# A change to a kernel

A Trainium2 kernel in raw Bass. Each change is traced through the code before it is run; then its result is given, and at the end why.

## The inputs

From the reference program:

~~~python
kernel_name = 'mk_gnn_preln_d4_gnn_r16_18b6f2'
~~~

The reference program's inputs, by name, type and shape:

~~~text
x: float32 [3125, 128]
src: int32 [100000]
dst: int32 [100000]
edge_attr_16: float32 [100000, 16]
edge_type_8: int32 [100000]
edge_weight: float32 [100000]
L0_gnn_W: float32 [128, 128]
L0_gnn_att_src: float32 [8, 16]
L0_gnn_att_dst: float32 [8, 16]
L0_gnn_bias: float32 [128]
L0_gnn_gamma: float32 [128]
L0_gnn_beta: float32 [128]
L1_gnn_comp1: float32 [8, 8]
L1_gnn_V1: float32 [8, 128, 128]
L1_gnn_bias1: float32 [128]
L1_gnn_comp2: float32 [8, 8]
L1_gnn_V2: float32 [8, 128, 128]
L1_gnn_bias2: float32 [128]
L2_gnn_Wq: float32 [128, 512]
L2_gnn_bq: float32 [512]
L2_gnn_Wk: float32 [128, 512]
L2_gnn_bk: float32 [512]
L2_gnn_Wv: float32 [128, 512]
L2_gnn_bv: float32 [512]
L2_gnn_Wskip: float32 [128, 128]
L2_gnn_bskip: float32 [128]
L2_gnn_Wbeta: float32 [384]
L2_gnn_gn_weight: float32 [128]
L2_gnn_gn_bias: float32 [128]
L2_gnn_gn_mean_scale: float32 [128]
L3_gnn_ee_w1: float32 [16, 128]
L3_gnn_ee_b1: float32 [128]
L3_gnn_ee_g1: float32 [128]
L3_gnn_ee_bb1: float32 [128]
L3_gnn_ee_w2: float32 [128, 128]
L3_gnn_ee_b2: float32 [128]
L3_gnn_mlp_w1: float32 [128, 128]
L3_gnn_mlp_b1: float32 [128]
L3_gnn_mlp_g1: float32 [128]
L3_gnn_mlp_bb1: float32 [128]
L3_gnn_mlp_w2: float32 [128, 128]
L3_gnn_mlp_b2: float32 [128]
L3_gnn_mlp_g2: float32 [128]
L3_gnn_mlp_bb2: float32 [128]
~~~

## The kernel

This version passes the check below. Parts that the changes do not touch are left out, as marked.

~~~python
from contextlib import ExitStack
import concourse.bass as bass
from concourse import mybir
F32 = mybir.dt.float32
I32 = mybir.dt.int32
ALU = mybir.AluOpType
ACT = mybir.ActivationFunctionType
AX_X = mybir.AxisListType.X
P = 128
N = 3125
E = 100000
D = 128
NT = -(-N // P)
NLAST = N - (NT - 1) * P
NP = NT * P
# ... lines 16 to 18 left out
K = 2 * SS
# ... lines 20 to 22 left out
assert ST + NT - 1 <= SS and SS == 4 * JB and SETS % NQ == 0
# ... lines 24 to 32 left out
PR = PC * PB
assert NB + TN - 1 <= PR and PR % 4 == 0
FAR, FLOOR = 2.0 ** 60, 2.0 ** 58
NW = NT * D
ARENA = 30720
def build(nc, t, out):
    ctx = ExitStack()
    with ctx:
# ... lines 41 to 43 left out
        def sem(name):
            stage_sems.append(nc.alloc_semaphore(name=name))
            return stage_sems[-1]
# ... lines 47 to 52 left out
        X = sb("X", [P, NW])
        H = sb("H", [P, NW])
        HT = sb("HT", [P, NP])
# ... lines 56 to 65 left out
        att = sb("att", [P, K * 8])
# ... lines 67 to 72 left out
        A = sb("arena", [P, ARENA])
        PS = ctx.enter_context(nc.psum_tensor("PS", [P, 4096], F32))
# ... lines 75 to 98 left out
        def bc_mid(ap, n):
            return ap.unsqueeze(1).to_broadcast([ap.shape[0], n, ap.shape[1]])
        def bcast_load(eng, dst, src):
            return eng.dma_start(dst, src.partition_broadcast(P))
        def load_tiles(eng, row, at, top):
            _, values = nc.values_load_multi_w_load_instructions(row[0:1, bass.ds(at, 4)], engines=[eng], min_val=0, max_val=top,
# ... lines 105 to 118 left out
        def stage_norm(name, table=False, then=None):
            s_cen, s_sq, s_var, s_std, s_h, s_t = (sem(name + x) for x in ("_cen", "_sq", "_var", "_std", "_h", "_t"))
            s_e, s_o, s_te = sem(name + "_e"), sem(name + "_o"), sem(name + "_te")
# ... lines 122 to 124 left out
            with nc.Block() as block:
                if table:
                    @block.sync
                    def _(sp):
                        sp.dma_start(es, edge_sum).then_inc(s_e, 16)
                        rows = tab_h.rearrange("(t p) f -> p t f", p=P)
                        for g, (a, b) in enumerate(GROUPS):
                            sp.wait_ge(s_h, g + 1)
                            sp.dma_start(rows[:, a:b, :], v3(H[:, a * D:b * D])).then_inc(s_o, 16)
                        sp.wait_ge(s_o, 112)
# ... lines 135 to 142 left out
                def _(dve):
                    ch = Chain(name + "_c", dve)
                    ch(dve.tensor_reduce(mu, v3(X[:]), AX_X, ALU.add))
# ... lines 146 to 149 left out
                    for g, (a, b) in enumerate(GROUPS):
                        dve.wait_ge(s_sq, g + 1)
                        ins = dve.tensor_reduce(var[:, a:b], v3(sq[:, a * D:b * D]), AX_X, ALU.add)
# ... lines 153 to 168 left out
                def _(act):
# ... lines 170 to 176 left out
                    if not table:
                        for g, (a, b) in enumerate(GROUPS):
                            act.wait_ge(s_t, g + 1)
                            nc.scalar.copy(HT[:, a * P:b * P], PS[:, a * P:b * P]).then_inc(s_te, 1)
# ... lines 181 to 211 left out
        def stage_begin():
# ... lines 213 to 241 left out
            assert o + 2 * NW <= 30464
            ad = A[:, 30464:30464 + NT * 8]
            with nc.Block() as block:
# ... lines 245 to 273 left out
                def _(pool):
# ... lines 275 to 292 left out
                    nc.gpsimd.tensor_tensor(v3(dsts), tab[:, :, 0:D], bc_mid(adb, NT), ALU.mult).then_inc(s_ad, 1)
                @block.scalar
                def _(act):
# ... lines 296 to 300 left out
                    for g, (a, b) in enumerate(GROUPS):
                        act.wait_ge(s_t, g + 1)
                        nc.scalar.copy(HT[:, a * P:b * P], PS[:, a * P:b * P]).then_inc(s_te, 1)
                    for g, (a, b) in enumerate(GROUPS):
                        act.wait_ge(s_mm, g + 1)
                        nc.scalar.copy(tab[:, a:b, 0:D], v3(PS[:, a * D:b * D])).then_inc(s_ev, 1)
                @block.vector
                def _(dve):
# ... lines 309 to 334 left out
                    ch(dve.tensor_reduce(mu, v3(X[:]), AX_X, ALU.add))
# ... lines 336 to 339 left out
                    for g, (a, b) in enumerate(GROUPS):
                        dve.wait_ge(s_sq, g + 1)
                        ins = dve.tensor_reduce(lvar[:, a:b], v3(sq[:, a * D:b * D]), AX_X, ALU.add)
# ... lines 343 to 361 left out
                    ch(dve.tensor_tensor(v3(srcs), tab[:, :, 0:D], bc_mid(asb, NT), ALU.mult))
                    dve.tensor_reduce(tab[:, :, D:D + 8], srcs.rearrange("p (t h c) -> p t h c", t=NT, c=16), AX_X,
# ... lines 364 to 371 left out
                    ch(dve.tensor_reduce(ad.rearrange("p (t h) -> p t h", h=8),
                                         dsts.rearrange("p (t h c) -> p t h c", t=NT, c=16), AX_X, ALU.add))
                @block.tensor
                def _(pe):
# ... lines 376 to 380 left out
                    project_tiles(pe, HT, w, s_mm, s_te)
# ... lines 382 to 392 left out
        def gather_sets(pool, name, table, idx, G, width, idx_now, full, frees):
# ... lines 394 to 397 left out
            def two_rounds(i, last):
                for r in range(2):
                    for q in range(NQ):
                        for f, per in frees:
# ... lines 402 to 405 left out
                            pool.sem_inc(s_dummy, 1)
# ... lines 407 to 409 left out
                        if q == 0:
                            pool.wait_ge(s_ix, i * 2 + r + 1)
                            pool.sem_inc(s_dummy, 1)
# ... lines 413 to 419 left out
            assert rounds % 2 == 0
# ... lines 421 to 423 left out
        def each_set(eng, step, between=()):
            at = 0
            for part in tuple(between) + (None,):
                with eng.Fori(at, at + 2 if part else SETS // NQ - 1) as i:
                    for q in range(NQ):
                        step(i, q, i * NQ + q, NQ)
                if part:
                    part()
                    at += 2
# ... lines 433 to 435 left out
        def after(i, q, n=1):
            return i + (q + n) // NQ, (q + n) % NQ, i * NQ + (q + n)
        def stage_aggregate(name, acc, chunks, heads=0, spill=None, width=D, table=None, idx=None,
                            edge_w=None):
            W = sum(chunks)
            o = acc[1]
            ACC = A[:, acc[0]:acc[0] + NT * W]
# ... lines 443 to 446 left out
            Y = [A[:, o + 8 * W * i:o + 8 * W * (i + 1)] for i in range(2)] if heads or edge_w is not None else None
            o += 16 * W if Y else 0
# ... lines 449 to 453 left out
            assert o + 128 <= ARENA, (name, o)
            RG = 4 if len(chunks) == 2 or edge_w is not None else 8
# ... lines 456 to 464 left out
            with nc.Block() as block:
# ... lines 466 to 485 left out
                if heads:
                    @block.gpsimd
                    def _(pool):
                        pool.sem_inc(y_done, CR)
                        with pool.Fori(0, SETS // NQ) as i:
                            for q in range(NQ):
# ... lines 492 to 494 left out
                                y3 = Y[q % 2].rearrange("p (k f) -> p k f", f=W)
                                g3 = G[:, q * 8 * width:(q + 1) * 8 * width].rearrange("p (k f) -> p k f", f=width)
                                p3 = att[:, bass.ds(s * (8 * heads), 8 * heads)].rearrange("p (k h) -> p k h", h=heads)
# ... lines 498 to 516 left out
                def _(act):
                    if heads == 4:
                        act.sem_inc(ya_done, CR)
                        with act.Fori(0, SETS // NQ) as i:
                            for q in range(NQ):
# ... lines 522 to 524 left out
                                act.sem_inc(s_dd, 1)
                                y3 = Y[q % 2].rearrange("p (k f) -> p k f", f=W)
                                for k in range(8):
                                    for h in (2, 3):
                                        o = 258 + (h - 2) * D
                                        ins = nc.scalar.activation(
                                            y3[:, k, o:o + D], G[:, (q * 8 + k) * width:(q * 8 + k) * width + D],
                                            ACT.Copy, scale=att[:, bass.ds(s * 32 + (k * 4 + h), 1)])
                                ins.then_inc(ya_done, 1)
                    if edge_w is not None:
                        act.sem_inc(r_done, CR)
                        with act.Fori(0, SETS // NQ) as i:
                            for q in range(NQ):
# ... lines 538 to 540 left out
                                act.sem_inc(s_dd, 1)
                                y3 = Y[q % 2].rearrange("p (k f) -> p k f", f=W)
# ... lines 543 to 553 left out
                def _(pe):
                    pe.sem_inc(sum_done, CR)
                    if edge_w is not None:
                        pe.sem_inc(z_done, CR)
# ... lines 558 to 565 left out
                    def step(i, q, s, more):
# ... lines 567 to 577 left out
                        for u in range(4):
                            ss = s * 4 + u
                            pe.wait_ge(add_done, ss * 2 + (2 - 2 * RG + CR))
                            for c, wc in enumerate(chunks):
                                b, at = region(q * 4 + u, c), sum(chunks[:c])
                                for g in range(2):
                                    k = 2 * u + g
                                    rhs = (Y[q % 2][:, k * W + at:k * W + at + wc] if Y else
# ... lines 586 to 594 left out
                def _(dve):
                    ch = Chain(name + "_c0", dve)
                    ch(dve.memset(ACC, 0.0))
                    if edge_w is not None:
                        ch(dve.memset(GE[0:32, :], 1.0))
                        for y in Y:
                            ch(dve.memset(y.rearrange("p (k f) -> p k f", f=W)[:, :, 2 * D:2 * D + 1], 1.0))
                        dve.sem_inc(s_ones, 1)
                    dve.sem_inc(add_done, CR)
                    def prepare(i, q, s, load=lambda: None):
                        dve.wait_ge(sum_done, s * 4 + (4 - 8 + CR))
                        if heads:
                            nc.vector.tensor_tensor(v3(M[q % 2]), bc_mid(iota_row[:], 8),
# ... lines 608 to 620 left out
                    def add_up(q, s, tiles):
                        for u, n in enumerate(tiles):
                            ss = s * 4 + u
                            dve.wait_ge(sum_done, ss + 1 + CR)
                            if heads == 8:
                                dve.wait_ge(add_done, ss * 2 + CR)
                                a = ACC[:, bass.ds(n * W, W)]
                                b = region(q * 4 + u, 0)
                                nc.vector.tensor_tensor(a, a, PS[:, b:b + W], ALU.add).then_inc(add_done, 2)
                                continue
                            for v in range(2):
                                dve.wait_ge(add_done, ss * 2 + (v - 1 + CR))
                                lo, hi = ((0, W // 2), (W // 2, W))[v]
                                b = region(q * 4 + u, v if lead == 2 else 0) + (0 if lead == 2 else lo)
                                a = ACC[:, bass.ds(n * W + lo, hi - lo)]
# ... lines 636 to 647 left out
        def stage_gat(ad, aside):
            LAG, RG = 8, 12
            CH = SETS // 4
            RS, W = 6, 136
# ... lines 652 to 657 left out
            ACC = A[:, o + 6144:o + 6144 + NT * W]
            o += 6144 + NT * W
            assert o <= 24576
            Y = [att[:, 1088 * i:1088 * (i + 1)].rearrange("p (k h c) -> p k h c", k=8, h=8) for i in range(2)]
            E = [HT[:, 2560 + 256 * i:2816 + 256 * i] for i in range(2)]
            EX = [att[:, 2560 + 256 * i:2816 + 256 * i] for i in range(2)]
            XS, SC, DX = (att[:, 3072 + 256 * i:3328 + 256 * i] for i in range(3))
            RST = att[:, 3840:4097]
            KEY = [att[:, 4104 + 128 * i:4232 + 128 * i] for i in range(2)]
            FM, LM = att[:, 4360:4488], att[:, 4488:4616]
            pq, f8 = att[:, 4616:4620], att[:, 4624:4632]
            e1 = [att[:, 4640 + 64 * i:4704 + 64 * i] for i in range(2)]
            o = 4768
            T33, L33, R33 = (att[0:2, o + 136 * i:o + 136 * i + 132] for i in range(3))
            o += 408
            F32_, LB, RB, PV, QV = (att[0:2, o + 128 * i:o + 128 * (i + 1)] for i in range(5))
            o += 640
            OH, BD = att[0:2, o:o + 128], att[0:2, o + 128:o + 136]
            mx, dd, fx = (att[0:2, o + 136 + 4 * i:o + 140 + 4 * i] for i in range(3))
            delta = att[0:2, o + 148:o + 150]
            r0 = att[0:2, o + 152:o + 152 + CH]
            assert o + 200 <= 6656
            kf, kl, cont = (HT[0:2, K * i:K * (i + 1)] for i in range(3))
# ... lines 681 to 695 left out
            with nc.Block() as block:
# ... lines 697 to 735 left out
                def _(act):
                    def onehots(s):
# ... lines 738 to 740 left out
                        nc.scalar.activation(MT[s % 2], DB[s % 2], ACT.Abs, bias=pidx[:, 0:1], scale=-1.0
                                             ).then_inc(s_ab, 1)
                        act.wait_ge(s_ab, s + 1)
                        nc.scalar.activation(MT[s % 2], MT[s % 2], ACT.Relu, bias=ones[:, 0:1], scale=-1.0
                                             ).then_inc(mt_done, 1)
                    def copy_weights(s):
# ... lines 747 to 750 left out
                        nc.scalar.copy(Y[s % 2][:, :, :, 16], w).then_inc(copy_done, 1)
                    onehots(0)
                    for s in range(SETS + LAG):
# ... lines 754 to 758 left out
                        if b == 0:
# ... lines 760 to 762 left out
                            nc.scalar.copy(XS, B7[:, 128:384]).then_inc(x_done, 1)
# ... lines 764 to 773 left out
                def _(dve):
# ... lines 775 to 796 left out
                    def masks(c):
# ... lines 798 to 800 left out
                        ch(dve.tensor_tensor(r, bc_mid(k[:, 1:P], 2), bc_mid(k[:, 0:P - 1], 2), ALU.not_equal))
# ... lines 802 to 804 left out
                        dve.sem_inc(mask_done, 1)
# ... lines 806 to 810 left out
                    def chain(c):
# ... lines 812 to 815 left out
                        dve.tensor_copy(l3[:, :, 1:33], bc_mid(link[:, sl], 4))
                        dve.tensor_copy(b3, bc_mid(back[:, sl], 4))
# ... lines 818 to 821 left out
                        dve.sem_inc(r_done, 1)
                        dve.tensor_tensor_scan(R33, L33, T33, -BIG, ALU.add, ALU.max)
                        ch(dve.tensor_tensor_scan(RB[:, ::-1], LB[:, ::-1], F32_[:, ::-1], -BIG, ALU.add, ALU.max))
                        ch(dve.tensor_tensor(p3, r3[:, :, 0:32], bc_mid(cont[:, sl], 4), ALU.add))
                        dve.tensor_tensor(q3[:, :, 0:31], rb3[:, :, 1:32], bc_mid(cont[:, 32 * c + 1:32 * c + 32], 4),
# ... lines 827 to 830 left out
                        dve.scalar_tensor_tensor(BD.rearrange("p (g h) -> p g h", g=2), bc_mid(fx, 2), -1.0,
                                                 bc_in(delta, 4), ALU.add, ALU.mult).then_inc(pq_ready, 1)
                    def maxima(c):
# ... lines 834 to 836 left out
                        dve.sem_inc(p_done, 1)
# ... lines 838 to 845 left out
                    def rescale(c):
                        n = dve.value_load(ntile[0:1, 16 * c:16 * c + 1], min_val=0, max_val=NT - 1)
                        a = ACC[:, bass.ds(n * W, W)].rearrange("p (h c) -> p h c", c=17)
                        dve.wait_ge(add_done, 16 * c + 1)
                        ch(dve.scalar_tensor_tensor(a, bc_in(f8, 17), 1.0, a, ALU.add, ALU.mult))
                    def add_up(s):
# ... lines 852 to 854 left out
                        for u, n in enumerate(tiles):
# ... lines 856 to 858 left out
                            a, b = ACC[:, bass.ds(n * W, W)], (ss % RS) * 512
                            dve.tensor_tensor(a, a, PS[:, b:b + W], ALU.add).then_inc(add_done, 1)
# ... lines 861 to 906 left out
                def _(pe):
# ... lines 908 to 947 left out
                    def sums(s, half):
                        for u in range(2 * half, 2 * half + 2):
# ... lines 950 to 953 left out
                            for g in range(2):
                                k = 2 * u + g
                                ins = nc.tensor.matmul(PS[:, b:b + W], M[s % 2][:, k * P:(k + 1) * P],
# ... lines 957 to 973 left out
        def stage_sum(name, table, rel, aside=None, plan=None):
            RG, RM, GROUPS_N = 16, 4, -(-ST // 4)
            G = A[:, 0:RG * 1024]
            M = [att[:, 1024 * i:1024 * (i + 1)] for i in range(RM)]
            src, typ = HT[:, 0:2 * ST].bitcast(I32), HT[:, 2 * ST:4 * ST].bitcast(I32)
            pos = HT[0:1, 2368:2368 + SS].bitcast(I32)
# ... lines 980 to 983 left out
            with nc.Block() as block:
# ... lines 985 to 1012 left out
                def _(dve):
# ... lines 1014 to 1019 left out
                    else:
                        dve.wait_ge(s_ix, 16)
                        dve.sem_inc(s_rows, 1)
# ... lines 1023 to 1041 left out
                def _(pe):
# ... lines 1043 to 1047 left out
                    for s in range(SETS):
# ... lines 1049 to 1051 left out
                        at = load_tiles(mybir.EngineType.PE, pos, s * 4, 4 * RG - 1)
# ... lines 1053 to 1055 left out
                        for u, (n, e) in enumerate(zip(tiles, at)):
# ... lines 1057 to 1064 left out
        def bn_vector(dve, ch, Z, gamma, beta, v, mean_scale=None, by_group=None):
# ... lines 1066 to 1071 left out
            for a, b in GROUPS:
                dve.tensor_tensor(v3(Z[:, a * D:b * D]), v3(Z[:, a * D:b * D]), bc_mid(mean, b - a), ALU.subtract
# ... lines 1074 to 1080 left out
            ch(dve.tensor_tensor(v3(Z), v3(Z), bc_mid(std, NT), ALU.mult))
            if by_group is None:
                ch(dve.tensor_tensor(v3(Z), v3(Z), bc_mid(beta, NT), ALU.add))
                return
            for a, b in GROUPS:
                z = v3(Z[:, a * D:b * D])
                dve.tensor_tensor(z, z, bc_mid(beta, b - a), ALU.add).then_inc(by_group, 1)
# ... lines 1088 to 1100 left out
        def stage_gat_end(ACC):
# ... lines 1102 to 1107 left out
            bias, gam, bet, mean, var, std = (A[:, o + D * i:o + D * (i + 1)] for i in range(6))
            with nc.Block() as block:
                @block.sync
                def _(sp):
                    bcast_load(sp, bias, t["L0_gnn_bias"]).then_inc(s_w, 16)
# ... lines 1113 to 1115 left out
                def _(dve):
# ... lines 1117 to 1124 left out
                    for a, b in GROUPS:
                        z = v3(Z[:, a * D:b * D])
                        dve.tensor_tensor(z, z, bc_mid(bias, b - a), ALU.add).then_inc(bn[0], 1)
# ... lines 1128 to 1137 left out
        class RelTable:
# ... lines 1139 to 1171 left out
            def scalar(self, act):
                for a in range(NT):
# ... lines 1174 to 1177 left out
                    nc.scalar.copy(self.tb[a % 4][:, 512:1024], PS[:, b:b + 512]).then_inc(self.s_ea, 1)
            def tensor(self, pe, s_te):
                pe.wait_ge(self.s_w, 16)
                for a in range(NT):
# ... lines 1182 to 1186 left out
                    for c in range(2):
                        b = (a % 4) * 1024 + 512 * c
                        ins = nc.tensor.matmul(PS[:, b:b + 512], HT[:, a * P:(a + 1) * P],
                                               self.wr[:, 512 * c:512 * (c + 1)], start=True, stop=True)
                    ins.then_inc(self.s_mm, 1)
        def stage_rel_end(name, bias_ap, then):
            s_w, s_h, s_t, s_te = (sem(name + x) for x in ("_w", "_h", "_t", "_te"))
            bias = A[:, ARENA - D:ARENA]
            with nc.Block() as block:
                @block.sync
                def _(sp):
                    bcast_load(sp, bias, bias_ap).then_inc(s_w, 16)
# ... lines 1199 to 1203 left out
                def _(dve):
                    ch = Chain(name + "_c", dve)
                    dve.wait_ge(s_w, 16)
                    ch(dve.tensor_tensor(v3(H[:]), v3(PS[:, 0:NW]), bc_mid(bias, NT), ALU.add))
# ... lines 1208 to 1215 left out
                def _(act):
                    for g in range(7):
                        a, b = 512 * g, min(512 * g + 512, NP)
                        act.wait_ge(s_t, g + 1)
                        nc.scalar.copy(HT[:, a:b], PS[:, a:b]).then_inc(s_te, 1)
                    then.scalar(act)
        def stage_edge_sum(name, ACC, bias_ap, base):
            s_w, s_b, s_t, s_te, s_mm, s_me, s_o = (
# ... lines 1224 to 1227 left out
            w2, b2, bias = (A[:, o + D * i:o + D * (i + 1)] for i in range(3))
            assert o + 3 * D <= ARENA
            with nc.Block() as block:
                @block.sync
                def _(sp):
                    sp.dma_start(w2, t["L3_gnn_ee_w2"]).then_inc(s_w, 16)
                    bcast_load(sp, b2, t["L3_gnn_ee_b2"]).then_inc(s_w, 16)
                    bcast_load(sp, bias, bias_ap).then_inc(s_w, 16)
                    sp.wait_ge(s_me, 7)
                    sp.dma_start(edge_sum, S).then_inc(s_o, 16)
                    sp.wait_ge(s_o, 16)
# ... lines 1239 to 1260 left out
                def _(act):
                    for g, (lo, hi) in enumerate(GROUPS):
                        act.wait_ge(s_t, g + 1)
                        b = (g % 4) * 512
                        nc.scalar.copy(FT[:, lo * P:hi * P], PS[:, b:b + (hi - lo) * P]).then_inc(s_te, 1)
                @block.vector
                def _(dve):
                    ch = Chain(name + "_c", dve)
                    dve.wait_ge(s_w, 48)
                    dve.tensor_tensor(v3(S), bc_in(a3[:, :, 2 * D], D), bc_mid(b2, NT), ALU.mult).then_inc(s_b, 1)
                    ch(dve.tensor_tensor(v3(X[:]), a3[:, :, 0:D], v3(X[:]), ALU.add))
                    ch(dve.tensor_tensor(v3(X[:]), v3(X[:]), bc_mid(bias, NT), ALU.add))
# ... lines 1273 to 1278 left out
        class Queries:
            def __init__(self):
# ... lines 1281 to 1291 left out
                assert o + 528 <= 23000
                self.crow = A[0:4, 26500:26500 + NP]
                self.src = att[0:PB, 0:PC * P]
# ... lines 1295 to 1350 left out
            def scalar_first(self, act):
# ... lines 1352 to 1358 left out
                for half in range(2):
                    act.wait_ge(self.s_b7, 3 + half)
                    nc.scalar.copy(idx_pair[:, 4 * PB * half:4 * PB * (half + 1)], PS[:, o:o + 4 * PB]
                                   ).then_inc(self.s_b7e, 1)
            def tensor(self, pe, s_te):
                pe.wait_ge(self.s_b7e, 4)
                for g in range(7):
                    n = self.width(g)
                    x = HT[:, 512 * g:512 * g + n]
# ... lines 1368 to 1384 left out
            def scalar(self, act):
                for g in range(7):
                    if g >= 4:
                        act.wait_ge(self.s_uo[g % 4], 16)
                    for h in (0, 2):
                        act.wait_ge(self.s_u, 4 * g + h + 1)
                        o, src = self.move(g, h)
                        nc.scalar.activation(o, src, ACT.Identity, bias=self.b[:, h:h + 1]).then_inc(self.s_ua, 1)
                    act.wait_ge(self.s_c, g + 1)
                    n = self.width(g)
                    nc.scalar.activation(self.crow[:, 512 * g:512 * g + n], PS[0:4, 3584:3584 + n], ACT.Identity,
                                         bias=self.beta).then_inc(self.s_ce, 1)
# ... lines 1397 to 1405 left out
        def stage_attention():
            NG, RG, RU, W = PR // 4, 12, 6, 129
            ACC = A[:, 0:TN4 * W]
            o = TN4 * W
            G = A[:, o:o + RG * 4 * W]
            o += RG * 4 * W
# ... lines 1412 to 1418 left out
            T = [A[:, o + 4 * W * i:o + 4 * W * (i + 1)].rearrange("p (u e) -> p u e", e=W) for i in range(2)]
            o += 8 * W
            nf, hot = att[:, 4096:4096 + PR], att[0:TN, 5120:5120 + PR]
            assert o <= ARENA
            reset, cp = att[:, 0:2 * PR], att[:, 2 * PR:3 * PR]
            r2 = reset.rearrange("p (j v) -> p j v", v=2)
            o = 3 * PR
            rm = [att[:, o + 8 * i:o + 8 * (i + 1)] for i in range(4)]
            rr = [att[:, o + 32 + 8 * i:o + 40 + 8 * i] for i in range(4)]
            dd = [att[:, o + 64 + 4 * i:o + 68 + 4 * i] for i in range(4)]
            ff = [att[:, o + 80 + 4 * i:o + 84 + 4 * i] for i in range(8)]
            ct = att[0:TN, o + 128:o + 256]
            ni = att[:, o + 256:o + 257].bitcast(I32)
            nb = att[:, o + 257:o + 258]
# ... lines 1433 to 1440 left out
            with nc.Block() as block:
# ... lines 1442 to 1460 left out
                def _(pool):
                    for g in range(NG):
                        if g >= RG:
                            pool.wait_ge(sum_done, 2 * (g - RG + 1))
                        for u in range(4):
                            o = ((g % RG) * 4 + u) * W
# ... lines 1467 to 1471 left out
                def _(pe):
# ... lines 1473 to 1478 left out
                    def turn(g):
# ... lines 1480 to 1482 left out
                        for u in range(4):
                            o, b = ((g % RG) * 4 + u) * W, (g % 2) * 512 + u * P
# ... lines 1485 to 1504 left out
                    def sums(g):
# ... lines 1506 to 1509 left out
                        for v in range(2):
                            if g:
                                pe.wait_ge(acc_done, 4 * (g - 1) + 2 * v + 2)
                            for u in (2 * v, 2 * v + 1):
                                o, b = ((g % RG) * 4 + u) * W, 3072 + 512 * v + (u % 2) * W
                                ins = nc.tensor.matmul(PS[:, b:b + W], PB_[g % 2][:, u * P:(u + 1) * P], G[:, o:o + W],
# ... lines 1516 to 1527 left out
                def _(act):
                    def move_turned(g):
# ... lines 1530 to 1532 left out
                        nc.scalar.copy(XT[g % 2], PS[:, (g % 2) * 512:(g % 2) * 512 + 512]).then_inc(xt_done, 1)
                    def mask(g):
# ... lines 1535 to 1537 left out
                        nc.scalar.activation(MK[g % 3], DB[g % 3], ACT.Abs, bias=nb, scale=FAR).then_inc(mask_done, 1)
                    def move_back(g):
# ... lines 1540 to 1543 left out
                        nc.scalar.copy(PB_[g % 2], PS[:, b:b + 512]).then_inc(pb_done, 1)
                    def weights(g):
# ... lines 1546 to 1548 left out
                        for u in range(4):
                            ins = nc.scalar.activation(PT[g % 2][:, u * P:(u + 1) * P], T[g % 2][:, u, 0:P], ACT.Exp,
                                                       bias=rr[g % 4][:, 2 * u + 1:2 * u + 2], scale=-1.0)
# ... lines 1552 to 1567 left out
                def _(dve):
                    ch = Chain("a_c", dve)
                    dve.memset(G.rearrange("p (k f) -> p k f", f=W)[:, :, D:W], 1.0).then_inc(s_one, 1)
# ... lines 1571 to 1574 left out
                    for i in range(2):
                        dve.memset(T[i][:, :, P:W], FLOOR)
# ... lines 1577 to 1589 left out
                    dve.sem_inc(s_cpe, 1)
# ... lines 1591 to 1602 left out
                    def maxima(g):
# ... lines 1604 to 1606 left out
                        m = rm[g % 4].rearrange("p (u v) -> p u v", v=2)[:, :, 1]
                        ch(dve.tensor_reduce(m, T[g % 2], AX_X, ALU.min))
                        before = rr[(g - 1) % 4][:, 7:8] if g else 0.0
                        ch(dve.tensor_tensor_scan(rr[g % 4], reset[:, 8 * g:8 * g + 8], rm[g % 4], before, ALU.add,
                                                  ALU.min))
                        r = rr[g % 4].rearrange("p (u v) -> p u v", v=2)
                        dve.tensor_tensor(dd[g % 4], r[:, :, 0], r[:, :, 1], ALU.subtract).then_inc(d_done, 1)
                    def add_up(g, u, n):
                        if u == 0:
                            dve.wait_ge(f_done, g + 1)
                        if u % 2 == 0:
                            dve.wait_ge(sum_done, 2 * g + u // 2 + 1)
                        if g or u:
                            dve.wait_ge(acc_done, 4 * g + u)
                        a = ACC[:, bass.ds(n * W, W)]
                        b = 3072 + 512 * (u // 2) + (u % 2) * W
                        dve.scalar_tensor_tensor(a, a, ff[g % 8][:, u:u + 1], PS[:, b:b + W], ALU.mult, ALU.add
                                                 ).then_inc(acc_done, 1)
                    for i in range(1, NG + 3):
                        if i >= 3:
                            tiles = load_tiles(mybir.EngineType.DVE, npair, 4 * (i - 3), TN - 1)
                            for u in range(4):
                                add_up(i - 3, u, tiles[u])
                        if i <= NG:
                            for u in range(4):
                                logits(i - 1, u)
# ... lines 1633 to 1648 stand in the diff
            rd, ra = A[:, o:o + 100], A[:, o + 100:o + 200]
# ... lines 1650 to 1664 stand in the diff
                    bcast_load(sp, gw, t["L2_gnn_gn_weight"]).then_inc(s_w, 16)
                    bcast_load(sp, gb, t["L2_gnn_gn_bias"]).then_inc(s_w, 16)
                    bcast_load(sp, gm, t["L2_gnn_gn_mean_scale"]).then_inc(s_w, 16)
                    sp.wait_ge(s_ae, 1)
                    sp.dma_start(a_rows, aR).then_inc(s_ar, 16)
                    sp.wait_ge(s_ar, 16)
                    sp.dma_start(aT.rearrange("h (t n) -> h t n", n=TW), a_rows.rearrange("t (h n) -> h t n", h=4)
                                 ).then_inc(s_ar, 16)
                @block.tensor
                def _(pe):
# ... lines 1675 to 1680 stand in the diff
                            if a >= 2:
                                pe.wait_ge(s_ze, a - 1)
                            for u in range(4):
                                b = (a % 2) * 512 + u * P
                                ins = nc.tensor.transpose(PS[:, b:b + P], a4[:, 4 * a + u, 0:D], ident[:])
                            ins.then_inc(s_zt, 1)
                        if a > 0:
                            c = a - 1
# ... lines 1689 to 1717 stand in the diff
                        act.wait_ge(s_gin, g + 1)
                        nc.scalar.activation(T1[:, a * D:b * D], OUT[:, a * D:b * D], ACT.Gelu).then_inc(s_gelu, 1)
# ... lines 1720 to 1726 stand in the diff
                def _(dve):
                    ch = Chain("t_c", dve)
                    den = a4[:, :, D]
                    ch(dve.tensor_scalar(rd, den, 1e-16, None, ALU.add))
                    ch(dve.reciprocal(rd, rd))
                    ch(dve.tensor_scalar(rd, rd, 0.25, None, ALU.mult))
                    dve.tensor_tensor(ra, den, rd, ALU.mult).then_inc(s_ra, 1)
                    def normalise(g):
                        lo, hi = GROUPS[g]
                        z = a4[:, 4 * lo:4 * hi, 0:D]
                        dve.tensor_tensor(z, z, bc_in(rd[:, 4 * lo:4 * hi], D), ALU.mult).then_inc(s_zn, 1)
                    normalise(0)
# ... lines 1739 to 1768 stand in the diff
                    for a, b in GROUPS:
                        c = slice(a * D, b * D)
                        dve.tensor_tensor(OUT[:, c], OUT[:, c], SK[:, c], ALU.add).then_inc(bn[0], 1)
                    ch(dve.tensor_tensor(X[:], X[:], H[:], ALU.add))
                    dve.wait_ge(bn[0], len(GROUPS))
                    bn_vector(dve, ch, OUT, gw, gb, (mean, var, std, bn), mean_scale=gm, by_group=s_gin)
                    for g, (a, b) in enumerate(GROUPS):
                        c = slice(a * D, b * D)
                        dve.wait_ge(s_gelu, g + 1)
                        dve.tensor_tensor(X[:, c], X[:, c], T1[:, c], ALU.add)
        EP, EQ = 125, E // 125
        class PairPlan:
            def __init__(self):
                self.s_ld, self.s_key, self.s_kb, self.s_n, self.s_st = (
                    sem("pp_" + x) for x in ("ld", "key", "kb", "n", "st"))
                self.last = H[0:1, 800:800 + NB].bitcast(I32)
                self.key, self.step = H[0:1, 1600:1600 + NB], H[0:1, 2400:2400 + NB]
                self.one = HT[0:1, 4 * ST:4 * ST + NB]
                self.keyb, self.junk = H[0:PB, 0:NB], H[0:PB, 800:800 + NB]
                o = 2784
                self.jf, self.ej, self.nf, self.oob = (HT[0:PB, o + PC * i:o + PC * (i + 1)] for i in range(4))
                self.n_i = HT[0:PB, o + 4 * PC:o + 5 * PC].bitcast(I32)
            def scalar(self, act):
                act.dma_start(self.last, t["dst"].rearrange("s (g e) -> (s g) e", g=2)[:, P - 1:P]
                              .rearrange("s o -> o s"), allow_slow_non_contiguous=True).then_inc(self.s_ld, 16)
                act.wait_ge(self.s_key, 1)
# ... lines 1795 to 1855 left out
        class RelationWeights:
            def __init__(self, base):
# ... lines 1858 to 1861 left out
                assert base + 4224 <= ARENA
# ... lines 1863 to 1890 left out
        class EdgeStatistics:
            def __init__(self):
# ... lines 1893 to 1896 left out
                self.at = A[0:EP, 16384:16384 + EQ * 16]
                B, o = att, 4096
# ... lines 1899 to 1909 left out
            def loads(self, sp):
                sp.dma_start(self.at, t["attr"].rearrange("(p q) f -> p (q f)", p=EP)).then_inc(self.s_ld, 16)
# ... lines 1912 to 1928 left out
            def tensor(self, pe):
                def column_sums():
                    pe.wait_ge(self.s_ld, 80)
                    for c in range(25):
                        ins = nc.tensor.matmul(PS[:, 3584:4096], ones[0:EP, :], self.at[:, c * 512:(c + 1) * 512],
                                               start=(c == 0), stop=(c == 24))
                    ins.then_inc(self.s_m, 1)
                def gram():
                    pe.wait_ge(self.s_cen, 1)
                    for c in range(100):
                        a = self.at[:, c * P:(c + 1) * P]
# ... lines 1940 to 1953 left out
            def vector(self, dve):
# ... lines 1955 to 1968 left out
                def centre():
                    dve.wait_ge(self.s_m, 1)
                    ch(dve.tensor_reduce(mean, PS[:, 3584:4096].rearrange("p (q f) -> p f q", f=16), AX_X, ALU.add))
                    ch(dve.tensor_scalar(mean, mean, 1.0 / E, None, ALU.mult))
                    ch(dve.tensor_tensor(self.dm, mean[0:16, :], ident[0:16, 0:16], ALU.mult))
                    ch(dve.tensor_reduce(self.mcol, self.dm, AX_X, ALU.add))
                    a3 = self.at.rearrange("p (q f) -> p q f", f=16)
                    dve.tensor_tensor(a3, a3, bc_mid(mean[0:EP, :], EQ), ALU.subtract).then_inc(self.s_cen, 1)
                def fold():
# ... lines 1978 to 1980 left out
                    ch(dve.tensor_reduce(cov, PS[0:16, 3712:3712 + P].rearrange("p (b f) -> p f b", f=16), AX_X,
# ... lines 1982 to 1996 left out
        def stage_gin_layer(name, Z, w_ap, vecs, last):
# ... lines 1998 to 2003 left out
            with nc.Block() as block:
# ... lines 2005 to 2017 left out
                def _(pe):
                    pe.wait_ge(s_w, 64)
                    transpose_tiles(pe, Z, s_h, s_t)
                    project_tiles(pe, HT, w, s_mm, s_te)
                    bn_tensor(pe, Z, SQ, bn)
                @block.scalar
                def _(act):
                    for g in range(7):
                        lo, hi = 512 * g, min(512 * g + 512, NP)
                        act.wait_ge(s_t, g + 1)
                        nc.scalar.copy(HT[:, lo:hi], PS[:, lo:hi]).then_inc(s_te, 1)
                    bn_scalar(act, Z, SQ, var, std, bn)
                @block.vector
                def _(dve):
                    ch = Chain(name + "_c", dve)
                    for lo, hi in GROUPS:
                        if last:
                            dve.sem_inc(s_h, 1)
# ... lines 2036 to 2040 left out
                    for g, (lo, hi) in enumerate(GROUPS):
                        dve.wait_ge(s_mm, g + 1)
                        c = slice(lo * D, hi * D)
                        dve.tensor_tensor(v3(Z[:, c]), v3(PS[:, c]), bc_mid(b, hi - lo), ALU.add).then_inc(bn[0], 1)
# ... lines 2045 to 2119 left out
~~~

## The check

Each version is built for the chip and then run in the instruction-level simulator with its race detector on. The run must end, and the outputs must be finite and agree with the reference within bounds. A version can fail by a data race, a semaphore race, a deadlock, NaN or inf, wrong values, a read of memory that it has not written, or a refusal by the build. The simulator fills memory that was never written with NaN and refuses most reads of bytes that still belong to an earlier tile. The race detector takes semaphore waits and drains, with what follows from them, as order. Queue order serves between TensorE's matmuls and transposes, except in the row-tile case below; on another engine it does not order a compute instruction's write after an earlier compute instruction's read, whatever the distance. It also counts as data races, when nothing orders them, two engines on one PSUM bank and 32-partition quadrant, reads included; two matmuls from different row tiles of one tiling mode into one bank and quadrant; and two Pool instructions in which different Q7 cores both read or both write the same 16 partitions, the cores being counted from each operand's start partition. A wait on an engine's compute instruction covers its earlier compute instructions. Most reads of SBUF or PSUM bytes last written under another tensor's name are refused, padding included.

## Change 1, to the kernel above

~~~diff
--- before.py
+++ after.py
@@ -1633,16 +1633,20 @@
                             maxima(i - 1)
             return ACC
         def stage_transformer_end(ACC):
-            names = ("w", "zn", "zt", "ze", "at", "ae", "o", "oe", "ske", "tm", "gr", "pk", "sig", "gin", "gelu")
-            s_w, s_zn, s_zt, s_ze, s_at, s_ae, s_o, s_oe, s_ske, s_tm, s_gr, s_pk, s_sig, s_gin, s_gelu = (
+            names = ("w", "zn", "zt", "ze", "at", "ae", "o", "oe", "ske", "gr", "pk", "sig", "gin", "gelu")
+            s_w, s_zn, s_zt, s_ze, s_at, s_ae, s_o, s_oe, s_ske, s_gr, s_pk, s_sig, s_gin, s_gelu = (
                 sem("t_" + x) for x in names)
             bn = bn_sems("t")
             s_ar, s_ra = sem("t_ar"), sem("t_ra")
             o = TN4 * 129
             OUT, SK, T1 = (A[:, o + NW * i:o + NW * (i + 1)] for i in range(3))
             o += 3 * NW
-            wv, wsk = A[:, o:o + 512], A[:, o + 512:o + 640]
-            bv = A[0:4, o + 640:o + 768]
+            W = D + 1
+            s_wc, s_gt = sem("t_wc"), sem("t_gt")
+            wv, wsk = att[:, 4608:4608 + 4 * W].rearrange("p (h f) -> p h f", h=4), att[:, 5124:5124 + W]
+            bv = att[0:4, 5253:5253 + W]
+            wprod, bdot = att[:, 5384:5896], att[:, 5900:5901]
+            go, gs = att[:, 5904:5904 + NT], att[:, 5936:5936 + NT]
             vec = [A[:, o + 768 + D * i:o + 896 + D * i] for i in range(10)]
             bsk, wb1, wb2, wb3, gw, gb, gm, mean, var, std = vec
             o += 768 + 1280
@@ -1650,15 +1654,14 @@
             gt, sg = A[:, o + 200:o + 225], A[:, o + 232:o + 257]
             zt = [A[:, o + 260 + 512 * i:o + 772 + 512 * i] for i in range(2)]
             aT, aR = att[0:4, 0:NP], att[0:TN4, NP:NP + P]
-            TM = [A[:, o + 1540 + 256 * i:o + 1796 + 256 * i] for i in range(2)]
-            assert o + 2052 <= ARENA
+            assert o + 1540 <= ARENA
             a4 = ACC.rearrange("p (t f) -> p t f", f=129)
             with nc.Block() as block:
                 @block.sync
                 def _(sp):
-                    sp.dma_start(wv, t["L2_gnn_Wv"]).then_inc(s_w, 16)
-                    sp.dma_start(wsk, t["L2_gnn_Wskip"]).then_inc(s_w, 16)
-                    sp.dma_start(bv, t["L2_gnn_bv"].rearrange("(h c) -> h c", h=4)).then_inc(s_w, 16)
+                    sp.dma_start(wv[:, :, 0:D], t["L2_gnn_Wv"].rearrange("i (h c) -> i h c", h=4)).then_inc(s_w, 16)
+                    sp.dma_start(wsk[:, 0:D], t["L2_gnn_Wskip"]).then_inc(s_w, 16)
+                    sp.dma_start(bv[:, 0:D], t["L2_gnn_bv"].rearrange("(h c) -> h c", h=4)).then_inc(s_w, 16)
                     bcast_load(sp, bsk, t["L2_gnn_bskip"]).then_inc(s_w, 16)
                     for i, w in enumerate((wb1, wb2, wb3)):
                         bcast_load(sp, w, t["L2_gnn_Wbeta"][i * D:(i + 1) * D]).then_inc(s_w, 16)
@@ -1675,6 +1678,7 @@
                     pe.wait_ge(s_ra, 1)
                     nc.tensor.transpose(PS[0:TN4, 1024:1024 + P], ra, ident[:]).then_inc(s_at, 1)
                     pe.wait_ge(s_w, 160)
+                    pe.wait_ge(s_wc, 1)
                     for a in range(NT + 1):
                         if a < NT:
                             pe.wait_ge(s_zn, a // 4 + 1)
@@ -1689,29 +1693,37 @@
                             if c >= 2:
                                 pe.wait_ge(s_oe, c - 1)
                                 pe.wait_ge(s_ske, c - 1)
+                                pe.wait_ge(s_gr, c - 1)
                             b = 3072 + (c % 2) * 512
-                            nc.tensor.matmul(PS[:, b:b + D], HT[:, c * P:(c + 1) * P], wsk, start=True, stop=True)
+                            nc.tensor.matmul(PS[:, b:b + W], HT[:, c * P:(c + 1) * P], wsk, start=True, stop=True)
                             b = 2048 + (c % 2) * 512
                             pe.wait_ge(s_ze, c + 1)
                             pe.wait_ge(s_ar, 32)
                             for h in range(4):
-                                nc.tensor.matmul(PS[:, b:b + D], zt[c % 2][:, h * P:(h + 1) * P],
-                                                 wv[:, h * D:(h + 1) * D], start=(h == 0), stop=False)
-                            nc.tensor.matmul(PS[:, b:b + D], aT[:, c * P:(c + 1) * P], bv, start=False, stop=True).then_inc(s_o, 1)
+                                nc.tensor.matmul(PS[:, b:b + W], zt[c % 2][:, h * P:(h + 1) * P],
+                                                 wv[:, h, :], start=(h == 0), stop=False)
+                            nc.tensor.matmul(PS[:, b:b + W], aT[:, c * P:(c + 1) * P], bv, start=False, stop=True).then_inc(s_o, 1)
                     pe.wait_ge(s_ske, NT)
+                    pe.wait_ge(s_gr, NT)
                     bn_tensor(pe, OUT, T1, bn)
                 @block.scalar
                 def _(act):
                     act.wait_ge(s_at, 1)
                     nc.scalar.copy(aR, PS[0:TN4, 1024:1024 + P]).then_inc(s_ae, 1)
-                    for a in range(NT):
-                        act.wait_ge(s_zt, a + 1)
-                        if a >= 2:
-                            act.wait_ge(s_o, a - 1)
-                        nc.scalar.copy(zt[a % 2].rearrange("p (h u n) -> p u h n", h=4, u=4),
-                                       PS[:, (a % 2) * 512:(a % 2) * 512 + 512]
-                                       .rearrange("p (u h n) -> p u h n", u=4, h=4)).then_inc(s_ze, 1)
-                    act.wait_ge(s_gr, NT)
+                    for a in range(NT + 1):
+                        if a < NT:
+                            act.wait_ge(s_zt, a + 1)
+                            if a >= 2:
+                                act.wait_ge(s_o, a - 1)
+                            nc.scalar.copy(zt[a % 2].rearrange("p (h u n) -> p u h n", h=4, u=4),
+                                           PS[:, (a % 2) * 512:(a % 2) * 512 + 512]
+                                           .rearrange("p (u h n) -> p u h n", u=4, h=4)).then_inc(s_ze, 1)
+                        if a > 0:
+                            c = a - 1
+                            act.wait_ge(s_o, c + 1)
+                            b = 2048 + (c % 2) * 512
+                            nc.scalar.copy(OUT[:, c * D:(c + 1) * D], PS[:, b:b + D]).then_inc(s_oe, 1)
+                    act.wait_ge(s_gt, 1)
                     nc.scalar.activation(sg, gt, ACT.Sigmoid).then_inc(s_sig, 1)
                     bn_scalar(act, OUT, T1, var, std, bn)
                     for g, (a, b) in enumerate(GROUPS):
@@ -1720,7 +1732,8 @@
                 @block.gpsimd
                 def _(pool):
                     for c in range(NT):
-                        pool.wait_ge(s_tm, 2 * c + 2)
+                        pool.wait_ge(s_oe, c + 1)
+                        pool.wait_ge(s_ske, c + 1)
                         sk = SK[:, c * D:(c + 1) * D]
                         nc.gpsimd.tensor_tensor(sk, sk, OUT[:, c * D:(c + 1) * D], ALU.subtract).then_inc(s_pk, 1)
                 @block.vector
@@ -1739,30 +1752,29 @@
                     dve.wait_ge(s_w, 160)
                     dve.tensor_tensor(wb1, wb1, wb3, ALU.add)
                     ch(dve.tensor_tensor(wb2, wb2, wb3, ALU.subtract))
-                    for a in range(NT + 3):
+                    w3 = wprod.rearrange("p (h f) -> p h f", h=4)
+                    ch(dve.tensor_tensor(w3, wv[:, :, 0:D], bc_mid(wb1, 4), ALU.mult))
+                    ch(dve.tensor_reduce(wv[:, :, D], w3, AX_X, ALU.add))
+                    dve.tensor_tensor(w3[:, 0, :], wsk[:, 0:D], wb2, ALU.mult)
+                    dve.tensor_tensor(w3[:, 1, :], bsk, wb2, ALU.mult)
+                    ch(dve.tensor_tensor(w3[0:4, 2, :], bv[:, 0:D], wb1[0:4, :], ALU.mult))
+                    dve.tensor_reduce(wsk[:, D:W], w3[:, 0, :], AX_X, ALU.add)
+                    dve.tensor_reduce(bdot, w3[:, 1, :], AX_X, ALU.add)
+                    ch(dve.tensor_reduce(bv[:, D:W], w3[0:4, 2, :], AX_X, ALU.add))
+                    dve.sem_inc(s_wc, 1)
+                    for a in range(NT + 1):
                         if a % 4 == 0 and a // 4 + 1 < len(GROUPS):
                             normalise(a // 4 + 1)
-                        if 1 <= a <= NT:
+                        if a >= 1:
                             c = a - 1
                             dve.wait_ge(s_o, c + 1)
                             b = (c % 2) * 512
-                            dve.tensor_copy(OUT[:, c * D:(c + 1) * D], PS[:, 2048 + b:2048 + b + D]).then_inc(s_oe, 1)
                             dve.tensor_tensor(SK[:, c * D:(c + 1) * D], PS[:, 3072 + b:3072 + b + D], bsk, ALU.add
                                               ).then_inc(s_ske, 1)
-                        if 2 <= a <= NT + 1:
-                            c = a - 2
-                            dve.wait_ge(s_ske, c + 1)
-                            dve.wait_ge(s_oe, c + 1)
-                            if c >= 2:
-                                dve.wait_ge(s_gr, c - 1)
-                            dve.tensor_tensor(TM[c % 2][:, 0:D], OUT[:, c * D:(c + 1) * D], wb1, ALU.mult
-                                              ).then_inc(s_tm, 1)
-                            dve.tensor_tensor(TM[c % 2][:, D:2 * D], SK[:, c * D:(c + 1) * D], wb2, ALU.mult
-                                              ).then_inc(s_tm, 1)
-                        if a >= 3:
-                            c = a - 3
-                            dve.wait_ge(s_tm, 2 * c + 2)
-                            dve.tensor_reduce(gt[:, c:c + 1], TM[c % 2], AX_X, ALU.add).then_inc(s_gr, 1)
+                            dve.tensor_scalar(go[:, c:c + 1], PS[:, 2048 + b + D:2048 + b + W], bdot, None, ALU.add)
+                            dve.tensor_copy(gs[:, c:c + 1], PS[:, 3072 + b + D:3072 + b + W]).then_inc(s_gr, 1)
+                    dve.wait_ge(s_gr, NT)
+                    dve.tensor_tensor(gt, go, gs, ALU.add).then_inc(s_gt, 1)
                     dve.wait_ge(s_sig, 1)
                     dve.wait_ge(s_pk, NT)
                     ch(dve.tensor_tensor(v3(SK), v3(SK), bc_in(sg, D), ALU.mult))
~~~

### Trace

1. Hunks in order.
   - Names: `tm` is dropped from the semaphore list; `s_wc` and `s_gt` are added.
   - Buffers: `W = 129`. `wv`, `wsk`, `bv` move from the arena to `att` 4608 to 5382. `wprod` (5384:5896), `bdot` (5900), `go` (5904:5929) and `gs` (5936:5961) are new in `att`.
   - `TM` is gone and the assert becomes `o + 1540 <= ARENA`.
   - SP: three loads now write the first 128 columns of each 129-wide weight row.
   - PE: one `s_wc` wait, one `s_gr, c - 1` wait, one `s_gr, NT` wait; matmuls are 129 wide into banks 4/5 (2048, 2560) and 6/7 (3072, 3584).
   - ACT: the loop runs to `NT + 1` and now copies `OUT` out of banks 4/5, incrementing `s_oe`; the sigmoid waits `s_gt`.
   - Pool: waits `s_oe` and `s_ske` in place of `s_tm`.
   - DVE: builds the extra weight columns, keeps the `SK` add, drops the `OUT` copy and the `TM` products, reads column 128 of banks 4/5 and 6/7 into `go` and `gs`, then forms `gt`.

2. `att` layout. `wv` occupies 4608 + 516 = 5124, where `wsk` starts; 5124 + 129 = 5253 is `bv`; that ends at 5382, before `wprod` at 5384. `wprod` ends at 5896, `bdot` is 5900, `go` ends at 5929, `gs` at 5961. `aT` takes 0:3200 and `aR` 3200:3328, where NP = 25 * 128 = 3200. Nothing overlaps, and other stages index `att` past 6000. The arena demand only falls, by 512 columns.

3. Is every byte of the new weight rows written before PE reads it? Columns 0 to 127 come from DMA, covered by `pe.wait_ge(s_w, 160)`: ten loads still increment it (wv, wsk, bv, bsk, three Wbeta parts, gw, gb, gm). Column 128 of `wv` comes from `tensor_reduce(wv[:, :, D], w3, ...)`, that of `wsk` and `bv` from the first and last of the three reduces before `dve.sem_inc(s_wc, 1)`. The last is wrapped in `ch`, whose wait covers the earlier DVE instructions. `Chain` itself is in left-out lines, but its use here matches every other use. `pe.wait_ge(s_wc, 1)` closes the reads.

4. Order inside the DVE preparation. `wb1` is written unchained, then `ch` on `wb2` covers it. `w3` is written under `ch`, and the reduce reads it under `ch`, so the overwrite of `w3[:, 0, :]` comes after that read. Products 0, 1 and 2 go to separate 128-column slices and the third is chained before the reduces. Operands all start at partition 0. No hazard remains.

5. Arithmetic. The old gate was the sum of `OUT * (w1 + w3)` and `SK * (w2 - w3)`. `OUT` is z·Wv + a·bv, so column 128 carries Wv·wb1 and bv·wb1. `SK` is x·Wskip + bskip, so column 128 carries Wskip·wb2 while `bdot` supplies bskip·wb2. `go` adds `bdot` once and `gt = go + gs`. The value agrees up to rounding.

6. Could the loops lock? PE trip a=1 transposes tile 1, then for c=0 needs `s_ze` 1, given by ACT trip 0, and `s_ar` 32. ACT trip 1 moves tile 1 (`s_ze` 2) and waits `s_o` 1, which PE posts in its trip 1. For c=2 PE needs `s_oe`, `s_ske`, `s_gr` at 1, posted for c=0. At a middle trip, a=12: ACT gives `s_ze` 13 after `s_o` 11, then waits `s_o` 12; PE in trip 12 needs `s_ze` 11 to transpose and 12 for its matmuls. Last trip, a=25: ACT waits `s_o` 25 and PE needs only `s_ze` 25. `normalise(g)` runs at DVE trips 0, 4, 8 and so on, ahead of PE's need for tile 4g: DVE trip 4(g-1) needs `s_o` at most 4g-4. No cycle.

7. Bank reuse by PE. Writing bank 4 for c=2 comes after `s_oe` 1 (the ACT read), `s_ske` 1 and `s_gr` 1. The `s_gr` increment sits on the `gs` copy, which follows the `go` read on DVE; a wait on it covers the earlier instruction. Banks 6/7 are read by DVE only. These writes are ordered.

8. Who reads banks 4/5, and is there an order between the readers? For c=0, ACT does `act.wait_ge(s_o, c + 1)` and then `nc.scalar.copy(OUT[:, c * D:(c + 1) * D], PS[:, b:b + D])` with b = 2048, floats 2048 to 2175. DVE does `dve.wait_ge(s_o, c + 1)`, the `SK` add from bank 6, and then `dve.tensor_scalar(go[:, c:c + 1], PS[:, 2048 + b + D:2048 + b + W], bdot, ...)` with b = 0, float 2176. A bank is 512 floats, so both lie in bank 4 (2048 to 2559), in all four quadrants.

9. Could some wait join them? DVE's loop waits only on `s_o`; it never waits on `s_oe`. ACT's loop waits on `s_zt` and `s_o` and never on `s_gr` or `s_ske`. The `s_o` increment precedes both readers but puts neither ahead of the other. PE's joint waits order its write for c+2 after both, not the two reads. `normalise` adds no wait on ACT. The same holds at c=12 (bank 4) and c=24 (bank 4), and at odd c in bank 5. The pair is unordered on all 25 tiles. The Trainium skill's PSUM page says that ScalarE and VectorE reads of one bank and quadrant collide even at disjoint columns, and the check counts reads. In the old code the `OUT` copy was on DVE, so no second engine read these banks.

10. Remaining places. Pool reads `OUT` after `s_oe` and `SK` after `s_ske`, the writers' own semaphores. DVE later waits `s_pk, NT`, which carries them to the `OUT` add. `gt` is written after `dve.wait_ge(s_gr, NT)`, covering `go` and `gs`; the sigmoid waits `s_gt`. `bn_tensor` starts after `s_ske` and `s_gr` at NT; ACT's own reads precede its `bn_scalar`, and `bn[0]` increments come after `s_pk`, hence after `s_oe`.

11. Weighing. Layout, initialisation, arithmetic and progress hold up. The ACT copy of `OUT` and the DVE read of the gate column share banks 4 and 5 with only the common `s_o` wait, and no schedule orders them by semaphore. A PSUM bank conflict reported as a data race, at tile c=0, is the expected first failure.

Verdict before the run: it fails with a data race (chance of passing: 3 in 100).

### Result

The version failed with a data race.

~~~text
PsumBankConflict: PSUM bank conflict (core 0): Activation READ(PS) and the earlier DVE READ(PS) both use PSUM bank 4, partitions 0-31, and nothing orders them: the earlier instruction is DVE instruction #7743 and engine Activation is only synchronized with DVE instructions through #7740.
Prior Instruction I-71822 : DVE TensorScalarPtr out=[dt.float32@att_set+5904:[[6656, 128], [1, 1]]] in=[dt.float32@PS_set+2176:[[4096, 128], [1, 1]], dt.float32@att_set+5900:[[6656, 128], [1, 1]]] op0=AluOpType.add reverse0=False op1=AluOpType.bypass reverse1=False apply_transpose=False is_tensor_scalar_addr=False is_scalar_tensor_tensor=False is_tensor_tensor_scan=False negate_second_output=False 
Current Instruction I-71565 : ACT TensorCopy wait:S[t_o]>=1 out=[dt.float32@arena_set+12900:[[30720, 128], [1, 128]]] in=[dt.float32@PS_set+2048:[[4096, 128], [1, 128]]]  update:S[t_oe]++1
~~~

## Trying a fix

Steps 8 and 9 found this: the earlier DVE read at PS+2176 is the `go` read, the ACT read at PS+2048 the `OUT` copy, both in bank 4. A repair can order them; a DVE wait on `s_oe` does, keeping the copy on ACT.

~~~diff
--- before.py
+++ after.py
@@ -1772,4 +1772,5 @@
                             dve.tensor_tensor(SK[:, c * D:(c + 1) * D], PS[:, 3072 + b:3072 + b + D], bsk, ALU.add
                                               ).then_inc(s_ske, 1)
+                            dve.wait_ge(s_oe, c + 1)
                             dve.tensor_scalar(go[:, c:c + 1], PS[:, 2048 + b + D:2048 + b + W], bdot, None, ALU.add)
                             dve.tensor_copy(gs[:, c:c + 1], PS[:, 3072 + b + D:3072 + b + W]).then_inc(s_gr, 1)
~~~

For each tile DVE now reads bank 4 or 5 after the ACT copy, and PE's `s_gr` and `s_oe` waits keep the next write behind both. The new wait could lock, but ACT posts `s_oe` c+1 after `s_zt` c+2 and `s_o` c+1, which PE posts without DVE's current trip. Banks 6 and 7 keep one reader. A fault in left-out lines or in the moved buffers, hidden by the early stop, is the remaining risk. Chance of passing: 90 in 100.

The patched version passed the check.

The pass confirms that one wait on `s_oe` orders the two reads and locks nothing in the simulator; it was not run on a chip. It cures the fault and keeps the change whole. It also holds the `gs` copy, which reads another bank, behind the `OUT` copy. A wait on `s_gr` at c + 1 before the ACT copy, in place of the new DVE wait, would order the two reads the other way; it was not run. The forecast's "`s_zt` c+2" is false for c=24: ACT's trip 25 skips the `s_zt` wait.

## Why change 1 failed

The deciding rule is that accesses of two engines to one PSUM bank and quadrant conflict when nothing orders them, reads included. It stands in the check and in the Trainium skill's page on PSUM.

A chip would be exposed too: that page reports colliding reads with status 1004 and mostly wrong data. Whether these short reads would overlap on every run is not known.

The trace in hindsight. The verdict before the run was right, and for the real cause; steps 8 and 9 decided it. One clause of step 6 is too narrow: in the last trip PE needs not only `s_ze` 25, since for c=24 it also waits `s_oe`, `s_ske` and `s_gr` at 23 and `s_ar` at 32. Those come from earlier tiles and from the two DMAs that carry `aR` to `aT`, so the finding of no cycle stands. The recounted values hold: ten loads give 160, `wv` ends at 5124, and `bv` ends at 5382. Steps 3 and 4 rested on `Chain`, whose lines are left out. The patched version keeps the weight columns, the layout and the PE waits, so its pass settles those doubts for the check only.

To carry over. When a change puts two engines on one PSUM bank and quadrant, as here when the evacuation of a matmul output was split between two readers, check that semaphores order their accesses. Unordered accesses conflict even at disjoint columns and even when both are reads, and a shared wait on the matmul does not order the readers.
